# A change to a kernel

A Trainium2 kernel in raw Bass. Each change is traced through the code before it is run; then its result is given, and at the end why.

## The inputs

From the reference program:

~~~python
kernel_name = 'mk_adj_preln_d2_adj_64_eb52b3'
_drawn_inputs = setup_inputs
def setup_inputs(seed: int = 0):
    np.random.seed(seed)
    _w = jnp.asarray
    def _rec_inputs():
        import jax
        import jax.numpy as jnp
        _gk = jax.random.key(seed)
        x = -0.006082 + 1.001 * jax.random.normal(jax.random.fold_in(_gk, 1), (128, 128, 64), jnp.float32)
        _a = jax.random.bernoulli(jax.random.fold_in(_gk, 2), 0.0625, (128, 128, 128))
        _a = jnp.logical_or(_a, jnp.swapaxes(_a, -1, -2))
        _a = jnp.logical_or(_a, jnp.eye(128, dtype=bool))
        _af = _a.astype(jnp.float32)
        _af = _af * jax.random.uniform(jax.random.fold_in(_gk, 3), (128, 128, 128), jnp.float32, 0.05, 4.42607)
        adj = _af
        return x, adj
    x, adj = _rec_inputs()
    def _L0_gnn_setup():
        import jax, jax.numpy as jnp
        import numpy as np
        key = jax.random.key(seed)
        ks = jax.random.split(key, 6)
        B, N, F, H, O = (2, 512, 64, 192, 64)
        x = jax.random.normal(ks[0], (B, N, F), dtype=jnp.float32)
        adj = jax.random.normal(ks[1], (B, N, N), dtype=jnp.float32)
        W1 = jax.random.normal(ks[2], (2 * F, H), dtype=jnp.float32) * (1.0 / np.sqrt(2 * F))
        b1 = jax.random.normal(ks[3], (H,), dtype=jnp.float32) * 0.02
        W2 = jax.random.normal(ks[4], (H, O), dtype=jnp.float32) * (1.0 / np.sqrt(H))
        b2 = jax.random.normal(ks[5], (O,), dtype=jnp.float32) * 0.02
        return {'x': x, 'adj': adj, 'W1': W1, 'b1': b1, 'W2': W2, 'b2': b2}
    _L0_gnn_all = _L0_gnn_setup()
    _L0_gnn_in = {k: v for k, v in _L0_gnn_all.items() if k in ('W1', 'b1', 'W2', 'b2', )}
    del _L0_gnn_all
    def _L1_gnn_setup():
        import jax, jax.numpy as jnp
        import numpy as np
        B, N, F_IN, F_OUT = (32, 2048, 64, 64)
        key = jax.random.key(seed)
        k1, k2, k3 = jax.random.split(key, 3)
        vertices = jax.random.normal(k1, (B, N, F_IN), dtype=jnp.float32)
        g_mat = jax.random.uniform(k2, (B, N, N), dtype=jnp.float32)
        W = jax.random.normal(k3, (F_OUT, F_IN), dtype=jnp.float32) * (1.0 / np.sqrt(F_IN))
        return {'vertices': vertices, 'g_mat': g_mat, 'W': W}
    _L1_gnn_all = _L1_gnn_setup()
    _L1_gnn_in = {k: v for k, v in _L1_gnn_all.items() if k in ('W', )}
    del _L1_gnn_all
    return {
        "x": x,
        "adj": adj,
        "L0_gnn_W1": _L0_gnn_in["W1"],
        "L0_gnn_b1": _L0_gnn_in["b1"],
        "L0_gnn_W2": _L0_gnn_in["W2"],
        "L0_gnn_b2": _L0_gnn_in["b2"],
        "L1_gnn_W": _L1_gnn_in["W"],
    }
def setup_inputs(seed=0):
    import zlib
    import numpy as np
    out = dict(_drawn_inputs(seed))
    spreads = {}
    factors = {}
    for name, (base, spread) in spreads.items():
        noise = np.random.default_rng([zlib.crc32(name.encode()), seed]).standard_normal(out[name].shape)
        drawn = base * np.exp(spread * noise) if base else spread * noise
        out[name] = jnp.asarray(drawn.astype(out[name].dtype))
    for name, factor in factors.items():
        out[name] = (out[name] * factor).astype(out[name].dtype)
    return out
~~~

## The kernel

This version passes the check below. Parts that the changes do not touch are left out, as marked.

~~~python
from contextlib import ExitStack
import concourse.bass as bass
from concourse import mybir
F32 = mybir.dt.float32
F16 = mybir.dt.float16
I32 = mybir.dt.int32
ALU = mybir.AluOpType
ACT = mybir.ActivationFunctionType
AX_X = mybir.AxisListType.X
EPS = 1e-5
SLOTS = 4
BANKS = 2
PER_BANK = SLOTS // BANKS
RING = 3
REGULAR = 4
# ... lines 16 to 21 stand in the diff
STORE = 4
def gnn_kernel(nc, x, adjT, W1a, W1b, b1, W2, b2, W3T, IDENT, BEFORE, COUNT, out):
    N, B, F = x.shape
    H = W1a.shape[1]
    O = W2.shape[1]
    H2 = H - N
# ... lines 28 to 33 stand in the diff
    assert BODY % 2 == 0 and CHUNKS * BODY % RING == 0 and REGULAR * BODY // 2 % HOT_RING == 0 and HOT_RING == REGULAR + 2 and 1 << SHIFT == SLOTS and QUADS + 2 <= RING * BANKS
    with ExitStack() as ctx:
        def sb(name, shape, dt=F32):
            return ctx.enter_context(nc.sbuf_tensor(name, shape, dt))
        def sem(name):
            return ctx.enter_context(nc.semaphore(name))
        x_all = sb("x_all", [N, B, F])
        adj_all = sb("adj_all", [N, B, N])
        mask_all = sb("mask_all", [N, B, N], F16)
        code_kj = mask_all
        code_jk = sb("code_jk", [N, B, N], F16)
        w_pq = sb("w_pq", [F + 1, 2 * H])
        w2a = sb("w2a", [N, O])
        w2b = sb("w2b", [H2, O])
        w3t = sb("w3t", [F, O])
        b2_rows = sb("b2_rows", [N, O])
        ident = sb("ident", [N, N])
        loop_codes = sb("loop_codes", [N, SLOTS])
        to_scale = sb("to_scale", [N, 4])
        to_scale_i = to_scale[:, :].bitcast(I32)
# ... lines 54 to 60 stand in the diff
        shift1 = sb("shift1", [N, B])
        deg = sb("deg", [N, B])
# ... lines 63 to 68 stand in the diff
        P = sb("P", [N, 2, H])
        PQ = sb("PQ", [N, 2, 2, 2 * H], F16)
        onehot_space = sb("onehot_space", [N, HOT_RING, SLOTS, N])
        onehot = onehot_space[:, :, :, :].bitcast(F16).rearrange("p c s (g n) -> p c s g n", g=2)
        scratch = onehot_space[:, :, :, :].rearrange("p c s n -> p (c s n)")
        stats1 = scratch[:, 0:6 * B].rearrange("p (b k) -> p b k", k=6)
        mom = scratch[:, 6 * B:10 * B].rearrange("p (k b) -> p k b", b=B)
        rows = scratch[:, 10 * B:11 * B]
        fits = scratch[:, 11 * B:12 * B]
        too_many = scratch[:, 12 * B:13 * B]
        edges_i = scratch[:, 13 * B:14 * B].bitcast(I32)
        rows_i = scratch[:, 14 * B:15 * B].bitcast(I32)
        owned = scratch[:, 15 * B:16 * B]
        upto = scratch[:, 16 * B:17 * B]
        before = scratch[:, 17 * B:18 * B]
        count = scratch[:, 18 * B:19 * B]
# ... lines 85 to 94 stand in the diff
        relu_row = sb("relu_row", [N, BANKS, ROW])
        hmT = sb("hmT", [N, 2, N])
        bias = sb("bias", [N, F])
# ... lines 98 to 103 left out
        h2 = sb("h2", [N, F])
        aggT = sb("aggT", [F, N])
        ring = ctx.enter_context(nc.psum_tensor("ring", [N, RING, BANKS, 512], F32))
# ... lines 107 to 118 stand in the diff
        codes_summed = sem("codes_summed")
        code_kj_ready = sem("code_kj_ready")
        code_jk_ready = sem("code_jk_ready")
        largest_ready = sem("largest_ready")
        largest_seen = sem("largest_seen")
        rows_counted = sem("rows_counted")
        fits_ready = sem("fits_ready")
# ... lines 126 to 131 stand in the diff
        pool_step = sem("pool_step")
        h1_ready = sem("h1_ready")
        transposed = sem("transposed")
        mixed = sem("mixed")
# ... lines 136 to 146 stand in the diff
        seeded = sem("seeded")
        gathered = sem("gathered")
        summed = sem("summed")
# ... lines 150 to 170 left out
        aggT_ready = sem("aggT_ready")
        y_ready = sem("y_ready")
# ... lines 173 to 181 stand in the diff
                    step(t * BODY + u, u)
            for b in range(rounds * BODY, B + TAIL):
                step(b, b % BODY)
        def exists(b):
            return not isinstance(b, int) or 0 <= b < B
        def place(u, i):
            return (CHUNKS * u + i) % RING
# ... lines 189 to 193 left out
        def any_loops(eng):
            return eng.snap(load(eng, 0, B - 1) + load(eng, 1, B - 1))
# ... lines 196 to 198 left out
        def wait_apart(eng, semaphore, value):
            if not isinstance(value, int):
                eng.reg_mov(until[eng.engine], value)
                eng.wait_ge(weights_ready, 1)
                value = until[eng.engine]
            eng.wait_ge(semaphore, value)
# ... lines 205 to 224 stand in the diff
                sp.dma_start(out[:, b, :], x_all[:, b, :]).then_inc(stored, 16)
            sp.wait_ge(stored, 16 * B // STORE)
        @block.tensor
        def _(pe):
            def codes(g):
                pe.wait_ge(mask_ready, g + 1)
                for q in range(QUADS):
                    quad = g * QUADS + q
                    later = not isinstance(g, int) or g > 0
                    if later:
                        pe.wait_ge(code_kj_ready, quad - QUADS + 1)
                    nc.tensor.matmul(bank[q], coder, mask_all[:, bass.ds(QUAD * quad, QUAD), :], start=True, stop=True)
                    if q >= 2 or later:
                        pe.wait_ge(code_jk_ready, quad - 2 + 1)
                    for i in range(QUAD):
# ... lines 240 to 265 stand in the diff
                    for part in range(2):
                        last = nc.tensor.matmul(dst, hot(s), parts[:, part, H:2 * H], start=False, stop=(part == 1),
                                                skip_group_check=True)
                return last
            def step(b, u):
                main = exists(b)
                parts = PQ[:, u % 2]
                for i in range(CHUNKS):
                    if main:
                        if i == 0:
                            pe.wait_ge(pq_ready, b + 1)
                        if i < REGULAR:
# ... lines 278 to 302 stand in the diff
                        elif exists(b):
                            pe.wait_ge(pq_ready, b + 1)
                        if exists(b + 1):
                            pe.wait_ge(h1T_ready, b + 2)
                            last = nc.tensor.matmul(pq_ps, h1T[:, :], w_pq[:, :], start=True, stop=True)
# ... lines 308 to 316 left out
                    if i == 3:
# ... lines 318 to 329 left out
                        if exists(b - 3):
                            pe.wait_ge(h2_ready, b - 2)
                            last = nc.tensor.matmul(aggT_ps, h2[:, :], adj_all[:, b - 3, :], start=True, stop=True)
                        if exists(b + 2) or exists(b - 1) or exists(b - 3):
                            last.then_inc(transposed, 1)
                if main:
                    with nc.tensor.If(some_loops > 0):
                        first, n = load(nc.tensor, 0, b), load(nc.tensor, 1, b)
                        with nc.tensor.If(n > 0):
                            with nc.tensor.Fori(0, n) as k:
# ... lines 340 to 348 stand in the diff
                    b = bass.ds(QUAD * quad, QUAD)
                    wait_apart(act, codes_summed, quad + 1)
                    nc.scalar.copy(code_kj[:, b, :], bank[q].rearrange("p (b j) -> p b j", b=QUAD)).then_inc(code_kj_ready, 1)
                    nc.scalar.copy(code_jk[:, b, :], bank[QUADS + q % 2].rearrange("p (b k) -> p b k", b=QUAD)).then_inc(code_jk_ready, 1)
# ... lines 353 to 379 stand in the diff
                            act.wait_ge(mixed, b + 1)
                        nc.scalar.copy(h1T[0:F, :], h1T_ps).then_inc(h1T_ready, 1)
                    if i == 0 and exists(b - 2):
# ... lines 383 to 386 left out
                        nc.scalar.copy(hmT[0:H2, 1, :], hmT_ps[1]).then_inc(hmT_ready, 1)
                    if i == 0 and exists(b - 4):
# ... lines 389 to 391 left out
                        nc.scalar.copy(aggT[:, :], aggT_ps).then_inc(aggT_ready, 1)
                    if i == 1 and exists(b - 1):
                        act.wait_ge(gathered, b * CHUNKS)
                        if exists(b - 2):
                            act.wait_ge(transposed, b + 2)
                        nc.scalar.activation(relu_row[:, :, :], ring[:, place(u, -1), :, 0:ROW], ACT.Relu).then_inc(relu_row_ready, 1)
                    if i == 2 and main:
                        act.wait_ge(rows_summed, b + 2)
                        if exists(b - 1):
                            act.wait_ge(onehot_row_ready, b)
# ... lines 402 to 417 stand in the diff
                            act.wait_ge(transposed, b + 2)
                        nc.scalar.activation(h2[:, :], x_all[:, b - 3, :], ACT.Relu, bias=shift2[:, k:k + 1],
                                             scale=rstd2[:, k:k + 1]).then_inc(h2_ready, 1)
                    if i == 4 and exists(b + 3):
                        if exists(b + 1):
                            act.wait_ge(transposed, b + 2)
                        nc.scalar.activation(h1[:, (u + 1) % 2, :], x_all[:, b + 3, :], ACT.Relu, bias=shift1[:, bass.ds(b + 3, 1)],
                                             scale=rstd1[:, bass.ds(b + 3, 1)]).then_inc(h1_ready, 1)
                if main:
                    with nc.scalar.If(some_loops > 0):
                        first, n = load(nc.scalar, 0, b), load(nc.scalar, 1, b)
                        with nc.scalar.If(n > 0):
                            act.wait_ge(summed, b * REGULAR + 3)
                            with nc.scalar.Fori(0, n) as k:
                                wait_apart(act, loop_summed, first + k + 1)
# ... lines 433 to 438 stand in the diff
            done = [0]
            def chain(ins):
                done[0] += 1
                ins.then_inc(dve_step, 1)
                dve.wait_ge(dve_step, done[0])
# ... lines 444 to 450 stand in the diff
            dve.wait_ge(consts_in, 16 * N_CONSTS)
            nc.vector.tensor_scalar(w_pq[0:F, H:2 * H], w1b, -1.0, None, ALU.mult)
            nc.vector.tensor_tensor(w_pq[0:F, 0:H], w_pq[0:F, 0:H], w1b, ALU.add)
# ... lines 454 to 460 stand in the diff
            nc.vector.tensor_reduce(to_scale[0:1, 1:2], post[0:1, 0:F + 1], AX_X, ALU.max).then_inc(largest_ready, 1)
            dve.wait_ge(largest_seen, 2)
            chain(nc.vector.tensor_copy(to_scale[:, 2:3], post[:, N:N + 1]))
            exponent = 1 << 23
            chain(nc.vector.tensor_scalar(to_scale_i[:, 3:4], to_scale_i[:, 2:3], 255 * exponent, None, ALU.bitwise_and))
            chain(nc.vector.tensor_scalar(to_scale_i[:, 3:4], to_scale_i[:, 3:4], float((127 - 100) * exponent), None, ALU.max))
            nc.vector.tensor_scalar(to_scale_i[:, 2:3], to_scale_i[:, 3:4], -1.0, float((2 * 127 + 8) * exponent), ALU.mult, ALU.add)
            chain(nc.vector.tensor_scalar(to_scale_i[:, 3:4], to_scale_i[:, 3:4], float(-8 * exponent), None, ALU.add))
# ... lines 469 to 494 stand in the diff
            nc.vector.tensor_copy(deg[:, :], edges_i)
            chain(nc.vector.tensor_scalar(rows_i, edges_i, float(SLOTS - 1 - COVERED), 0.0, ALU.add, ALU.max))
            chain(nc.vector.tensor_scalar(rows_i, rows_i, SHIFT, None, ALU.arith_shift_right))
# ... lines 498 to 524 stand in the diff
                for i in range(CHUNKS):
                    k = i if u % 2 == 0 else i - 1 + REGULAR
                    if (i > 0 if u % 2 else i < REGULAR) and exists(b - u % 2 + 2):
                        for s in range(k % 2 * 2, k % 2 * 2 + 2):
                            last = hot((b - u % 2) // 2 + 1, u - u % 2 + 2, k // 2, s)
                        if k % 2:
                            last.then_inc(onehot_ready, 1)
                    if main and i < REGULAR:
# ... lines 533 to 536 left out
                        else:
                            dve.wait_ge(summed, b * REGULAR + i)
# ... lines 539 to 555 stand in the diff
                            last = nc.vector.tensor_scalar(onehot_row[:, s, :], code_row[:, :], 2.0 * (COVERED + s) + 1.0, None,
                                                           ALU.is_equal)
                        last.then_inc(onehot_row_ready, 1)
                    if i == 3 and exists(b - 2):
# ... lines 560 to 570 stand in the diff
                        nc.vector.bn_stats(stats2[:, :], x_all[:, b - 2, :]).then_inc(stats2_ready, 1)
                    if i == 4 and exists(b - 4):
                        dve.wait_ge(mixed, b + 2)
                        nc.vector.tensor_tensor(x_all[:, b - 4, :], x_all[:, b - 4, :], out2_ps, ALU.add).then_inc(y_ready, 1)
# ... lines 575 to 584 stand in the diff
                        with nc.vector.If(n > 0):
                            with nc.vector.Fori(0, n) as k:
                                edges = bass.ds(k * SLOTS + COVERED, SLOTS)
                                wait_apart(dve, summed, b * REGULAR + REGULAR)
                                dve.wait_ge(gathered, b * CHUNKS + CHUNKS)
                                nc.vector.tensor_scalar(loop_codes[:, :], count_h[:, edges], 2.0, 1.0, ALU.mult,
                                                        ALU.add).then_inc(loop_codes_ready, 1)
                                wait_apart(dve, loop_codes_ready, first + k + 1)
                                for s in range(SLOTS):
                                    last = nc.vector.tensor_scalar(onehot_row[:, s, :], code_kj[:, b, :],
                                                                   loop_codes[:, s:s + 1], None, ALU.is_equal)
                                last.then_inc(onehot_loop_ready, 1)
# ... lines 597 to 613 stand in the diff
                        pool.wait_ge(loop_summed, load(nc.gpsimd, 0, b - 1) + load(nc.gpsimd, 1, b - 1) + 1)
                    pool.wait_ge(summed, b * REGULAR)
                    half = acc[:, (u + 1) % 2, 0, :]
                    nc.gpsimd.tensor_tensor(half, half, acc[:, (u + 1) % 2, 1, :], ALU.add).then_inc(half_ready, 1)
                    pool.wait_ge(half_ready, b)
                    nc.gpsimd.tensor_tensor(half[:, 0:H], half[:, 0:H], half[:, H:2 * H], ALU.add).then_inc(hm_ready, 1)
                if exists(b - 3):
                    k = (u + 1) % 2
                    wait_apart(pool, mv_ready, b - 2)
                    nc.gpsimd.tensor_scalar(ve2[:, :], mv[:, k, 1:2], EPS, None, ALU.add).then_inc(ve2_ready, 1)
                    pool.wait_ge(ve2_ready, b - 2)
                    if exists(b - 4):
                        pool.wait_ge(norm2_ready, b - 3)
                    if exists(b - 5):
                        pool.wait_ge(h2_ready, b - 4)
                    nc.gpsimd.tensor_tensor(rstd2[:, k:k + 1], ve2[:, :], half_power[:, :], ALU.pow).then_inc(rstd2_ready, 1)
                    pool.wait_ge(rstd2_ready, b - 2)
                    nc.gpsimd.tensor_tensor(neg2[:, :], mv[:, k, 0:1], rstd2[:, k:k + 1], ALU.mult).then_inc(neg2_ready, 1)
                    wait_apart(pool, neg2_ready, b - 2)
                    nc.gpsimd.tensor_scalar(shift2[:, k:k + 1], neg2[:, :], -1.0, None, ALU.mult).then_inc(norm2_ready, 1)
                if exists(b - 1):
                    pool.wait_ge(relu_row_ready, b)
                    half = relu_row[:, 0, :]
# ... lines 637 to 642 stand in the diff
                        pool.wait_ge(xb_ready, b - 1)
                    nc.gpsimd.tensor_tensor(bias[:, :], b2_rows[:, :], deg[:, bass.ds(b - 1, 1)].broadcast_to([N, F]),
# ... lines 645 to 650 stand in the diff
    import concourse.bacc as bacc
    from concourse.bass_utils import run_bass_kernel_spmd
    F = x.shape[2]
    N = x.shape[1]
# ... lines 655 to 675 left out
~~~

## The check

Each version is built for the chip and then run in the instruction-level simulator with its race detector on. The run must end, and the outputs must be finite and agree with the reference within bounds. A version can fail by a data race, a semaphore race, a deadlock, NaN or inf, wrong values, a read of memory that it has not written, or a refusal by the build. The simulator fills memory that was never written with NaN and refuses most reads of bytes that still belong to an earlier tile. The race detector takes semaphore waits and drains, with what follows from them, as order. Queue order serves between TensorE's matmuls and transposes, except in the row-tile case below; on another engine it does not order a compute instruction's write after an earlier compute instruction's read, whatever the distance. It also counts as data races, when nothing orders them, two engines on one PSUM bank and 32-partition quadrant, reads included; two matmuls from different row tiles of one tiling mode into one bank and quadrant; and two Pool instructions in which different Q7 cores both read or both write the same 16 partitions, the cores being counted from each operand's start partition. A wait on an engine's compute instruction covers its earlier compute instructions. Most reads of SBUF or PSUM bytes last written under another tensor's name are refused, padding included.

## Change 1, to the kernel above

~~~diff
--- before.py
+++ after.py
@@ -16,6 +16,7 @@
 CHUNKS = REGULAR + 1
 COVERED = REGULAR * SLOTS
 PARTS = 8
+GROUP = 2
 QUAD = 4
 HOT_RING = 6
 BODY = 6
@@ -28,6 +29,7 @@
     ROW = PER_BANK * H
     PER_PART = B // PARTS
     QUADS = PER_PART // QUAD
+    GROUPS = PARTS // GROUP
     LOOPED = (N - COVERED) // SLOTS
     SHIFT = SLOTS.bit_length() - 1
     assert N == 128 and B == N and F == O and N < H <= 256 and ROW <= 512 and 2 * H + 2 * O <= 512 and 4 * N <= 512
@@ -54,7 +56,8 @@
         ones_row = sb("ones_row", [1, N])
         ident_h = sb("ident_h", [N, N], F16)
         count_h = sb("count_h", [N, N], F16)
-        back = sb("back", [N, N], F16)
+        ones_h = sb("ones_h", [1, N], F16)
+        count_off = sb("count_off", [1, N], F16)
         ones = sb("ones", [N, N])
         half_power = sb("half_power", [N, 1])
         rstd1 = sb("rstd1", [N, B])
@@ -63,6 +66,7 @@
         loops = sb("loops", [1, 2, B], I32)
         first_row = sb("first_row", [N, B])
         end_row = sb("end_row", [N, B])
+        first_code = sb("first_code", [N, B], F16)
         spare = sb("spare", [N, B])
         h1 = sb("h1", [N, 2, F])
         h1T = sb("h1T", [F + 1, N])
@@ -85,10 +89,9 @@
         w1b = scratch[0:F, 19 * B:19 * B + H]
         coder = scratch[:, 21 * B:22 * B].bitcast(F16)[:, 0:N]
         onehot_row = sb("onehot_row", [N, SLOTS, N], F16)
-        owner = sb("owner", [N, N], F16)
-        nth = sb("nth", [N, N], F16)
-        by_row = sb("by_row", [N, 2, H + N])
-        P_row, ownerT = by_row[:, :, 0:H], by_row[:, :, H:H + N]
+        from_first = sb("from_first", [N, N], F16)
+        owner = sb("owner", [N, 2, N], F16)
+        ownerT = sb("ownerT", [N, 2, N])
         code_row = sb("code_row", [N, N], F16)
         start = sb("start", [N, ROW])
         acc = sb("acc", [N, 2, BANKS, ROW])
@@ -107,12 +110,13 @@
         prep = ctx.enter_context(nc.psum_tensor("prep", [N, 512], F32))
         post = ctx.enter_context(nc.psum_tensor("post", [N, 512], F32))
         bank = [ring[:, k // BANKS, k % BANKS, :] for k in range(RING * BANKS)]
+        tables = bank[-1].rearrange("p (k b) -> p k b", b=B)
         pq_ps, out1_ps, out2_ps = prep[:, 0:2 * H], prep[:, 2 * H:2 * H + O], prep[:, 2 * H + O:2 * H + 2 * O]
         hmT_ps = (post[:, 0:N], post[0:H2, N:2 * N])
         h1T_ps, aggT_ps = post[0:F, 2 * N:3 * N], post[0:F, 3 * N:4 * N]
-        code_row_ps, by_row_ps = post[:, 0:N], post[:, N:2 * N + H]
+        code_row_ps, ownerT_ps = post[:, 0:N], post[:, N:2 * N]
         consts_in = sem("consts_in")
-        x_in = sem("x_in")
+        x_in = [sem(f"x_in{g}") for g in range(PARTS)]
         adj_in = [sem(f"adj_in{g}") for g in range(PARTS)]
         weights_ready = sem("weights_ready")
         mask_ready = sem("mask_ready")
@@ -126,6 +130,8 @@
         owned_ready = sem("owned_ready")
         owned_sums = sem("owned_sums")
         tables_ready = sem("tables_ready")
+        ring_ready = sem("ring_ready")
+        stats1_ready = sem("stats1_ready")
         moments_ready = sem("moments_ready")
         norm1_ready = sem("norm1_ready")
         dve_step = sem("dve_step")
@@ -136,11 +142,11 @@
         h1T_ready = sem("h1T_ready")
         p_ready = sem("p_ready")
         pq_ready = sem("pq_ready")
+        p_part_ready = sem("p_part_ready")
         start_ready = sem("start_ready")
         onehot_ready = sem("onehot_ready")
         from_ready = sem("from_ready")
         owner_ready = sem("owner_ready")
-        nth_ready = sem("nth_ready")
         rows_summed = sem("rows_summed")
         rows_ready = sem("rows_ready")
         onehot_row_ready = sem("onehot_row_ready")
@@ -173,9 +179,12 @@
         stored = sem("stored")
         HEAD, TAIL = 3, 4
         N_CONSTS = 10
+        def lead(step):
+            for b in range(-HEAD, 0):
+                step(b, b % BODY)
         def graphs(eng, step):
-            for b in range(-HEAD, BODY):
-                step(b, b % BODY)
+            for b in range(BODY):
+                step(b, b)
             rounds = (B - HEAD) // BODY
             with eng.Fori(1, rounds) as t:
                 for u in range(BODY):
@@ -205,20 +214,10 @@
         block = ctx.enter_context(nc.Block())
         @block.sync
         def _(sp):
-            def load_part(g):
+            for g in range(PARTS):
                 b = slice(g * PER_PART, (g + 1) * PER_PART)
                 sp.dma_start(adj_all[:, b, :], adjT[:, b, :]).then_inc(adj_in[g], 16)
-            with nc.allow_non_contiguous_dma("small weights"):
-                for dst, src in ((before, BEFORE), (ident[:, :], IDENT), (count, COUNT),
-                                 (w_pq[0:F, 0:H], W1a), (w1b, W1b), (w_pq[F:F + 1, 0:H], b1)):
-                    sp.dma_start(dst, src).then_inc(consts_in, 16)
-                load_part(0)
-                for dst, src in ((w2a[:, :], W2[0:N, :]), (w2b[:, :], W2[N:H, :]), (w3t[:, :], W3T),
-                                 (b2_rows[:, :], b2.partition_broadcast(N))):
-                    sp.dma_start(dst, src).then_inc(consts_in, 16)
-            sp.dma_start(x_all[:, :, :], x).then_inc(x_in, 16)
-            for g in range(1, PARTS):
-                load_part(g)
+                sp.dma_start(x_all[:, b, :], x[:, b, :]).then_inc(x_in[g], 16)
             with sp.Fori(0, B // STORE) as t:
                 sp.wait_ge(y_ready, t * STORE + STORE)
                 b = bass.ds(t * STORE, STORE)
@@ -240,26 +239,15 @@
                         mask = mask_all[:, QUAD * quad + i, :]
                         last = nc.tensor.matmul(bank[QUADS + q % 2][:, i * N:(i + 1) * N], mask, coder, start=True, stop=True)
                     last.then_inc(codes_summed, 1)
+            codes(0)
             pe.wait_ge(largest_ready, 1)
             nc.tensor.matmul(post[0:1, 0:F + 1], to_scale[0:F + 1, 0:1], ident[0:F + 1, 0:F + 1], start=True,
                              stop=True).then_inc(largest_seen, 1)
             pe.wait_ge(largest_ready, 2)
             nc.tensor.matmul(post[:, N:N + 1], ones_row[:, :], to_scale[0:1, 1:2], start=True, stop=True).then_inc(largest_seen, 1)
-            codes(0)
             with pe.Fori(1, PARTS) as g:
                 codes(g)
-            pe.wait_ge(code_kj_ready, B // QUAD)
-            pe.wait_ge(code_jk_ready, B // QUAD)
-            for k in range(RING * BANKS):
-                nc.tensor.matmul(bank[k], coder, code_jk[:, 0:QUAD, :], start=True, stop=True)
-            pe.wait_ge(rows_counted, 1)
-            nc.tensor.matmul(post[:, 0:B], ones[:, :], rows, start=True, stop=True)
-            nc.tensor.matmul(post[:, N:2 * N], rows, ones[:, :], start=True, stop=True).then_inc(rows_summed, 1)
-            pe.wait_ge(owned_ready, 1)
-            nc.tensor.matmul(prep[:, 0:B], upto, owned, start=True, stop=True)
-            nc.tensor.matmul(prep[:, N:2 * N], too_many, before, start=True, stop=True).then_inc(owned_sums, 1)
-            pe.wait_ge(tables_ready, 1)
-            some_loops = any_loops(nc.tensor)
+            pe.wait_ge(weights_ready, 2)
             def gather(to, parts, hot):
                 for s in range(SLOTS):
                     dst = ring[:, to, s // PER_BANK, s % PER_BANK * H:(s % PER_BANK + 1) * H]
@@ -278,25 +266,32 @@
                             if u % 2 == 0:
                                 pe.wait_ge(onehot_ready, b * (REGULAR // 2) + i + 1)
                             hot = lambda s: onehot[:, hot_place(u // 2, i), s, u % 2, :]
+                            pe.wait_ge(seeded, b * REGULAR + i + 1)
                         else:
+                            pe.wait_ge(p_part_ready, b + 1)
+                            pe.wait_ge(summed, b * REGULAR + 2)
+                            for bank_ in range(BANKS):
+                                for part in range(2):
+                                    nc.tensor.matmul(ring[:, place(u, i), bank_, 0:ROW].rearrange("p (s h) -> p s h", h=H),
+                                                     owner[:, u % 2, :],
+                                                     parts[:, part, 0:H].unsqueeze(1).broadcast_to([N, PER_BANK, H]),
+                                                     start=(part == 0), stop=False, skip_group_check=True)
                             pe.wait_ge(onehot_row_ready, b + 1)
                             hot = lambda s: onehot_row[:, s, :]
-                        pe.wait_ge(seeded, b * CHUNKS + i + 1)
                         gather(place(u, i), parts, hot).then_inc(gathered, 1)
                     if i == 0 and main:
-                        pe.wait_ge(nth_ready, b + 1)
+                        pe.wait_ge(owner_ready, b + 1)
                         if exists(b - 4):
                             pe.wait_ge(aggT_ready, b - 3)
                         elif exists(b - 2):
                             pe.wait_ge(hmT_ready, b - 1)
                         else:
                             pe.wait_ge(h1T_ready, b + 2)
-                        nc.tensor.matmul(code_row_ps, code_jk[:, b, :], owner[:, :], start=True, stop=False)
-                        nc.tensor.matmul(code_row_ps, back[:, :], nth[:, :], start=False, stop=True)
-                        for part in range(2):
-                            nc.tensor.matmul(by_row_ps[:, 0:H], owner[:, :], parts[:, part, 0:H], start=(part == 0), stop=(part == 1))
-                        nc.tensor.matmul(by_row_ps[:, H:H + N], owner[:, :], ident_h[:, :], start=True,
-                                         stop=True).then_inc(rows_summed, 1)
+                        own = owner[:, u % 2, :]
+                        nc.tensor.matmul(code_row_ps, code_jk[:, b, :], own, start=True, stop=False)
+                        nc.tensor.matmul(code_row_ps, first_code[:, bass.ds(b, 1)].broadcast_to([N, N]), own, start=False, stop=False)
+                        nc.tensor.matmul(code_row_ps, ones_h[:, :], count_off[:, :], start=False, stop=True)
+                        nc.tensor.matmul(ownerT_ps, own, ident_h[:, :], start=True, stop=True).then_inc(rows_summed, 1)
                     if i == 1:
                         if exists(b - 5):
                             pe.wait_ge(y_ready, b - 4)
@@ -340,9 +335,29 @@
                                 pe.wait_ge(onehot_loop_ready, first + k + 1)
                                 pe.wait_ge(loop_seeded, first + k + 1)
                                 gather(place(u, CHUNKS), parts, lambda s: onehot_row[:, s, :]).then_inc(loop_gathered, 1)
+            lead(step)
+            pe.wait_ge(code_kj_ready, B // QUAD)
+            pe.wait_ge(code_jk_ready, B // QUAD)
+            for k in range(RING * BANKS - 1):
+                nc.tensor.matmul(bank[k], ident_h[:, :], code_jk[:, 0:QUAD, :], start=True, stop=True)
+            pe.wait_ge(rows_counted, 1)
+            nc.tensor.matmul(tables[:, 0, :], ones[:, :], rows, start=True, stop=True)
+            nc.tensor.matmul(tables[:, 1, :], rows, ones[:, :], start=True, stop=True).then_inc(rows_summed, 1)
+            pe.wait_ge(owned_ready, 1)
+            nc.tensor.matmul(tables[:, 2, :], upto, owned, start=True, stop=True)
+            nc.tensor.matmul(tables[:, 3, :], too_many, before, start=True, stop=True).then_inc(owned_sums, 1)
+            pe.wait_ge(tables_ready, 1)
+            nc.tensor.matmul(bank[-1], ident_h[:, :], code_jk[:, 0:QUAD, :], start=True, stop=True).then_inc(ring_ready, 1)
+            some_loops = any_loops(nc.tensor)
             graphs(nc.tensor, step)
         @block.scalar
         def _(act):
+            with nc.allow_non_contiguous_dma("small weights"):
+                for dst, src in ((w_pq[0:F, 0:H], W1a), (w1b, W1b), (w_pq[F:F + 1, 0:H], b1),
+                                 (before, BEFORE), (ident[:, :], IDENT), (count, COUNT),
+                                 (w2a[:, :], W2[0:N, :]), (w2b[:, :], W2[N:H, :]), (w3t[:, :], W3T),
+                                 (b2_rows[:, :], b2.partition_broadcast(N))):
+                    act.dma_start(dst, src).then_inc(consts_in, 16)
             def codes(g):
                 for q in range(QUADS):
                     quad = g * QUADS + q
@@ -353,27 +368,22 @@
             codes(0)
             with nc.scalar.Fori(1, PARTS) as g:
                 codes(g)
-            act.wait_ge(norm1_ready, 1)
-            act.wait_ge(tables_ready, 1)
-            some_loops = any_loops(nc.scalar)
             def seed(to, src):
                 dst = ring[:, to, :, 0:ROW].rearrange("p a (s h) -> p a s h", h=H)
                 return nc.scalar.copy(dst, src.unsqueeze(1).unsqueeze(1).broadcast_to([N, BANKS, PER_BANK, H]))
             def step(b, u):
                 main = exists(b)
                 for i in range(CHUNKS):
-                    if main:
+                    if main and i < REGULAR:
                         if i == 0:
                             act.wait_ge(p_ready, b + 1)
                         if i in (0, 1) and exists(b - 1):
                             act.wait_ge(summed, b * REGULAR - 1 + i)
                         if i == 2 and exists(b - 1):
                             act.wait_ge(relu_row_ready, b)
-                        if i in (3, 4):
-                            act.wait_ge(summed, b * REGULAR + i - 2)
-                        if i == 4:
-                            act.wait_ge(rows_ready, b + 1)
-                        seed(place(u, i), P[:, u % 2, :] if i < REGULAR else P_row[:, u % 2, :]).then_inc(seeded, 1)
+                        if i == 3:
+                            act.wait_ge(summed, b * REGULAR + 1)
+                        seed(place(u, i), P[:, u % 2, :]).then_inc(seeded, 1)
                     if i == 0 and exists(b + 1):
                         act.wait_ge(transposed, b + 2)
                         if main:
@@ -402,16 +412,15 @@
                         nc.scalar.copy(code_row[:, :], code_row_ps)
                         if exists(b - 2):
                             act.wait_ge(transposed, b + 2)
-                        nc.scalar.copy(by_row[:, u % 2, :], by_row_ps).then_inc(rows_ready, 1)
+                        nc.scalar.copy(ownerT[:, u % 2, :], ownerT_ps).then_inc(rows_ready, 1)
                     if i == 3 and exists(b + 1):
                         act.wait_ge(mixed, b + 2)
                         if exists(b - 1):
                             act.wait_ge(gathered, b * CHUNKS)
                         nc.scalar.copy(PQ[:, (u + 1) % 2, 0, :], pq_ps)
-                        if exists(b - 1):
-                            act.wait_ge(start_ready, b)
                         nc.scalar.copy(P[:, (u + 1) % 2, :], pq_ps[:, 0:H]).then_inc(p_ready, 1)
-                    if i == 3 and exists(b - 3):
+                        nc.scalar.activation(start[:, 0:H], pq_ps[:, 0:H], ACT.Relu, scale=spare[:, bass.ds(b + 1, 1)]).then_inc(start_ready, 1)
+                    if i == 4 and exists(b - 3):
                         k = (u + 1) % 2
                         wait_apart(act, norm2_ready, b - 2)
                         if exists(b - 4):
@@ -433,6 +442,12 @@
                                 seed(place(u, CHUNKS), P[:, u % 2, :]).then_inc(loop_seeded, 1)
                             wait_apart(act, loop_summed, first + n + 1)
                             act.reg_mov(until[act.engine], first + n)
+            act.wait_ge(norm1_ready, 1)
+            lead(step)
+            act.wait_ge(norm1_ready, GROUPS)
+            act.wait_ge(tables_ready, 1)
+            act.wait_ge(ring_ready, 1)
+            some_loops = any_loops(nc.scalar)
             graphs(nc.scalar, step)
         @block.vector
         def _(dve):
@@ -444,7 +459,7 @@
             nc.vector.memset(ones[:, :], 1.0)
             nc.vector.memset(ones_row[:, :], 1.0)
             nc.vector.memset(half_power[:, :], -0.5)
-            nc.vector.memset(back[:, :], -2.0 * SLOTS)
+            nc.vector.memset(ones_h[:, :], 1.0)
             nc.vector.memset(start[:, :], 0.0)
             nc.vector.memset(h1T[F:F + 1, :], 1.0).then_inc(loop_summed, 1)
             nc.vector.memset(w_pq[F:F + 1, H:2 * H], 0.0)
@@ -454,7 +469,13 @@
             nc.vector.tensor_tensor(upto, before, ident[:, :], ALU.add)
             nc.vector.scalar_tensor_tensor(coder, before, 2.0, ident[:, :], ALU.mult, ALU.add)
             nc.vector.tensor_scalar(count_h[:, :], count, 1.0, None, ALU.mult)
+            nc.vector.tensor_scalar(count_off[:, :], count[0:1, :], -2.0 * SLOTS, None, ALU.mult)
             nc.vector.tensor_scalar(ident_h[:, :], ident[:, :], 1.0, None, ALU.mult).then_inc(weights_ready, 1)
+            def mask(g):
+                b = slice(g * PER_PART, (g + 1) * PER_PART)
+                dve.wait_ge(adj_in[g], 16)
+                nc.vector.tensor_scalar(mask_all[:, b, :], adj_all[:, b, :], 0.0, None, ALU.is_gt).then_inc(mask_ready, 1)
+            mask(0)
             dve.wait_ge(weights_ready, 1)
             nc.vector.tensor_reduce(to_scale[0:F + 1, 0:1], w_pq[:, :], AX_X, ALU.max, apply_absolute_value=True).then_inc(largest_ready, 1)
             dve.wait_ge(largest_seen, 1)
@@ -469,26 +490,25 @@
             nc.vector.tensor_scalar(w_pq[:, :], w_pq[:, :], to_scale[0:F + 1, 2:3], None, ALU.mult)
             nc.vector.tensor_scalar(w2a[:, :], w2a[:, :], to_scale[:, 3:4], None, ALU.mult)
             nc.vector.tensor_scalar(w2b[:, :], w2b[:, :], to_scale[0:H2, 3:4], None, ALU.mult).then_inc(weights_ready, 1)
+            m_even, m_odd, s_even, s_odd = (stats1[:, :, k] for k in (1, 4, 2, 5))
             for g in range(PARTS):
-                b = slice(g * PER_PART, (g + 1) * PER_PART)
-                dve.wait_ge(adj_in[g], 16)
-                nc.vector.tensor_scalar(mask_all[:, b, :], adj_all[:, b, :], 0.0, None, ALU.is_gt).then_inc(mask_ready, 1)
-                if g == 0:
-                    dve.wait_ge(x_in, 16)
-                with nc.vector.Fori(0, QUADS) as q:
-                    for i in range(QUAD):
-                        b = g * PER_PART + q * QUAD + i
-                        last = nc.vector.bn_stats(stats1[:, b, :], x_all[:, b, :])
-                    last.then_inc(moments_ready, 1)
-            dve.wait_ge(moments_ready, B // QUAD)
-            m_even, m_odd, s_even, s_odd = (stats1[:, :, k] for k in (1, 4, 2, 5))
-            nc.vector.tensor_tensor(mom[:, 0, :], m_even, m_odd, ALU.add)
-            nc.vector.tensor_tensor(mom[:, 1, :], m_even, m_odd, ALU.subtract)
-            chain(nc.vector.tensor_tensor(mom[:, 2, :], s_even, s_odd, ALU.add))
-            nc.vector.tensor_scalar(mom[:, 0, :], mom[:, 0, :], 0.5, None, ALU.mult)
-            nc.vector.tensor_scalar(mom[:, 2, :], mom[:, 2, :], 1.0 / F, EPS, ALU.mult, ALU.add)
-            chain(nc.vector.scalar_tensor_tensor(mom[:, 3, :], mom[:, 1, :], 0.25, mom[:, 1, :], ALU.mult, ALU.mult))
-            nc.vector.tensor_tensor(mom[:, 3, :], mom[:, 3, :], mom[:, 2, :], ALU.add).then_inc(moments_ready, 1)
+                if g > 0:
+                    mask(g)
+                dve.wait_ge(x_in[g], 16)
+                for b in range(g * PER_PART, (g + 1) * PER_PART):
+                    last = nc.vector.bn_stats(stats1[:, b, :], x_all[:, b, :])
+                if g % GROUP < GROUP - 1:
+                    continue
+                last.then_inc(stats1_ready, 1)
+                dve.wait_ge(stats1_ready, g // GROUP + 1)
+                b = slice((g - GROUP + 1) * PER_PART, (g + 1) * PER_PART)
+                nc.vector.tensor_tensor(mom[:, 0, b], m_even[:, b], m_odd[:, b], ALU.add)
+                nc.vector.tensor_tensor(mom[:, 1, b], m_even[:, b], m_odd[:, b], ALU.subtract)
+                chain(nc.vector.tensor_tensor(mom[:, 2, b], s_even[:, b], s_odd[:, b], ALU.add))
+                nc.vector.tensor_scalar(mom[:, 0, b], mom[:, 0, b], -0.5, None, ALU.mult)
+                nc.vector.tensor_scalar(mom[:, 2, b], mom[:, 2, b], 1.0 / F, EPS, ALU.mult, ALU.add)
+                chain(nc.vector.scalar_tensor_tensor(mom[:, 3, b], mom[:, 1, b], 0.25, mom[:, 1, b], ALU.mult, ALU.mult))
+                nc.vector.tensor_tensor(mom[:, 3, b], mom[:, 3, b], mom[:, 2, b], ALU.add).then_inc(moments_ready, 1)
             dve.wait_ge(code_jk_ready, B // QUAD)
             chain(nc.vector.tensor_scalar(edges_i, code_jk[:, :, N - 1], 1.0, None, ALU.add))
             chain(nc.vector.tensor_scalar(edges_i, edges_i, 1, None, ALU.arith_shift_right))
@@ -498,27 +518,29 @@
             nc.vector.tensor_copy(rows, rows_i).then_inc(rows_counted, 1)
             dve.wait_ge(rows_summed, 1)
             dve.wait_ge(rows_counted, 1)
-            chain(nc.vector.tensor_scalar(fits, post[:, 0:B], float(N), None, ALU.is_le))
-            nc.vector.tensor_scalar(too_many, post[:, N:2 * N], float(N), None, ALU.is_gt)
+            chain(nc.vector.tensor_scalar(fits, tables[:, 0, :], float(N), None, ALU.is_le))
+            nc.vector.tensor_scalar(too_many, tables[:, 1, :], float(N), None, ALU.is_gt)
             nc.vector.tensor_tensor(owned, rows, fits, ALU.mult).then_inc(owned_ready, 1)
             dve.wait_ge(owned_ready, 1)
             chain(nc.vector.scalar_tensor_tensor(spare[:, :], owned, -float(SLOTS), deg[:, :], ALU.mult, ALU.add))
             chain(nc.vector.scalar_tensor_tensor(spare[:, :], fits, float(SLOTS * LOOPED), spare[:, :], ALU.mult, ALU.add))
-            chain(nc.vector.tensor_scalar(spare[:, :], spare[:, :], -float(COVERED + SLOTS * LOOPED), 1.0 / BANKS, ALU.add, ALU.mult))
+            chain(nc.vector.tensor_scalar(spare[:, :], spare[:, :], -float(COVERED + SLOTS * LOOPED), -1.0 / BANKS, ALU.add, ALU.mult))
             nc.vector.tensor_scalar(loops[0:1, 1, :], fits[0:1, :], -float(LOOPED), float(LOOPED), ALU.mult, ALU.add)
             dve.wait_ge(owned_sums, 1)
-            nc.vector.tensor_scalar(loops[0:1, 0, :], prep[0:1, N:2 * N], float(LOOPED), None, ALU.mult)
-            nc.vector.tensor_copy(end_row[:, :], prep[:, 0:B])
-            nc.vector.tensor_tensor(first_row[:, :], prep[:, 0:B], owned, ALU.subtract).then_inc(tables_ready, 1)
+            nc.vector.tensor_scalar(loops[0:1, 0, :], tables[0:1, 3, :], float(LOOPED), None, ALU.mult)
+            nc.vector.tensor_copy(end_row[:, :], tables[:, 2, :])
+            chain(nc.vector.tensor_tensor(first_row[:, :], tables[:, 2, :], owned, ALU.subtract))
+            nc.vector.tensor_scalar(first_code[:, :], first_row[:, :], 2.0 * SLOTS, None, ALU.mult).then_inc(tables_ready, 1)
             dve.wait_ge(tables_ready, 1)
-            dve.wait_ge(norm1_ready, 1)
+            dve.wait_ge(norm1_ready, GROUPS)
             some_loops = any_loops(nc.vector)
             def hot(pair, u, i, s):
                 return nc.vector.tensor_scalar(onehot[:, hot_place(u // 2, i), s, :, :], code_kj[:, bass.ds(2 * pair, 2), :],
                                                2.0 * (SLOTS * i + s) + 1.0, None, ALU.is_equal)
             def consume(u, to, first):
                 so_far = start[:, :].unsqueeze(1).broadcast_to([N, BANKS, ROW]) if first else acc[:, u % 2]
-                return nc.vector.scalar_tensor_tensor(acc[:, u % 2], ring[:, to, :, 0:ROW], 0.0, so_far, ALU.max, ALU.add)
+                return nc.vector.scalar_tensor_tensor(acc[:, u % 2], ring[:, to, :, 0:ROW], 0.0, so_far, ALU.max,
+                                                      ALU.subtract if first else ALU.add)
             def step(b, u):
                 main = exists(b)
                 at = bass.ds(b + 1, 1)
@@ -539,17 +561,11 @@
                         dve.wait_ge(gathered, b * CHUNKS + i + 1)
                         consume(u, place(u, i), i == 0).then_inc(summed, 1)
                     if i == 0 and exists(b + 1):
-                        if main:
-                            dve.wait_ge(rows_summed, b + 2)
-                        nc.vector.tensor_scalar(nth[:, :], count_h[:, :], first_row[:, at], None, ALU.is_ge).then_inc(from_ready, 1)
+                        nc.vector.tensor_scalar(from_first[:, :], count_h[:, :], first_row[:, at], None, ALU.is_ge).then_inc(from_ready, 1)
                     if i == 1 and exists(b + 1):
                         dve.wait_ge(from_ready, b + 2)
-                        nc.vector.scalar_tensor_tensor(owner[:, :], count_h[:, :], end_row[:, at], nth[:, :], ALU.is_lt,
+                        nc.vector.scalar_tensor_tensor(owner[:, (u + 1) % 2, :], count_h[:, :], end_row[:, at], from_first[:, :], ALU.is_lt,
                                                        ALU.mult).then_inc(owner_ready, 1)
-                    if i == 2 and exists(b + 1):
-                        dve.wait_ge(owner_ready, b + 2)
-                        nc.vector.scalar_tensor_tensor(nth[:, :], count_h[:, :], first_row[:, at], owner[:, :], ALU.subtract,
-                                                       ALU.mult).then_inc(nth_ready, 1)
                     if i == 2 and main:
                         dve.wait_ge(rows_ready, b + 1)
                         for s in range(SLOTS):
@@ -560,11 +576,11 @@
                         dve.wait_ge(xb_ready, b - 1)
                         dve.wait_ge(mixed, b + 2)
                         if exists(b + 1):
-                            dve.wait_ge(p_ready, b + 2)
+                            dve.wait_ge(start_ready, b + 2)
                         nc.vector.tensor_tensor(x_all[:, b - 2, :], x_all[:, b - 2, :], out1_ps, ALU.add).then_inc(x1_ready, 1)
                     if i == 3 and exists(b + 1):
-                        dve.wait_ge(p_ready, b + 2)
-                        nc.vector.tensor_tensor(PQ[:, (u + 1) % 2, 1, :], pq_ps, PQ[:, (u + 1) % 2, 0, :],
+                        dve.wait_ge(start_ready, b + 2)
+                        nc.vector.tensor_tensor(PQ[:, (u + 1) % 2, 1, H:2 * H], pq_ps[:, H:2 * H], PQ[:, (u + 1) % 2, 0, H:2 * H],
                                                 ALU.subtract).then_inc(pq_ready, 1)
                     if i == 3 and exists(b - 2):
                         wait_apart(dve, x1_ready, b - 1)
@@ -575,10 +591,6 @@
                     if i == 4 and exists(b - 2):
                         wait_apart(dve, stats2_ready, b - 1)
                         nc.vector.bn_aggr(mv[:, u % 2, :], stats2[:, :]).then_inc(mv_ready, 1)
-                    if i == 4 and exists(b + 1):
-                        dve.wait_ge(p_ready, b + 2)
-                        nc.vector.tensor_scalar(start[:, 0:H], P[:, (u + 1) % 2, :], 0.0, spare[:, at], ALU.max,
-                                                ALU.mult).then_inc(start_ready, 1)
                 if main:
                     with nc.vector.If(some_loops > 0):
                         first, n = load(nc.vector, 0, b), load(nc.vector, 1, b)
@@ -597,17 +609,17 @@
                                 dve.wait_ge(loop_summed, first + k + 1)
                                 dve.wait_ge(loop_gathered, first + k + 1)
                                 consume(u, place(u, CHUNKS), False).then_inc(loop_summed, 1)
+            lead(step)
             graphs(nc.vector, step)
         @block.gpsimd
         def _(pool):
-            pool.wait_ge(moments_ready, B // QUAD + 1)
-            nc.gpsimd.tensor_tensor(rstd1[:, :], mom[:, 3, :], half_power[:, :].broadcast_to([N, B]), ALU.pow).then_inc(pool_step, 1)
-            pool.wait_ge(pool_step, 1)
-            nc.gpsimd.tensor_tensor(shift1[:, :], mom[:, 0, :], rstd1[:, :], ALU.mult).then_inc(pool_step, 1)
-            pool.wait_ge(pool_step, 2)
-            nc.gpsimd.tensor_scalar(shift1[:, :], shift1[:, :], -1.0, None, ALU.mult).then_inc(norm1_ready, 1)
-            pool.wait_ge(tables_ready, 1)
-            some_loops = any_loops(nc.gpsimd)
+            for g in range(GROUPS):
+                b = slice(g * GROUP * PER_PART, (g + 1) * GROUP * PER_PART)
+                pool.wait_ge(moments_ready, g + 1)
+                nc.gpsimd.tensor_tensor(rstd1[:, b], mom[:, 3, b], half_power[:, :].broadcast_to([N, GROUP * PER_PART]),
+                                        ALU.pow).then_inc(pool_step, 1)
+                pool.wait_ge(pool_step, g + 1)
+                nc.gpsimd.tensor_tensor(shift1[:, b], mom[:, 0, b], rstd1[:, b], ALU.mult).then_inc(norm1_ready, 1)
             def step(b, u):
                 if exists(b - 1):
                     with nc.gpsimd.If(some_loops > 0):
@@ -637,6 +649,10 @@
                     nc.gpsimd.tensor_tensor(half, half, relu_row[:, 1, :], ALU.add).then_inc(half_row_ready, 1)
                     pool.wait_ge(half_row_ready, b)
                     nc.gpsimd.tensor_tensor(half[:, 0:H], half[:, 0:H], half[:, H:2 * H], ALU.add).then_inc(hm_row_ready, 1)
+                if exists(b + 1):
+                    pool.wait_ge(p_ready, b + 2)
+                    nc.gpsimd.tensor_tensor(PQ[:, (u + 1) % 2, 1, 0:H], P[:, (u + 1) % 2, :], PQ[:, (u + 1) % 2, 0, 0:H],
+                                            ALU.subtract).then_inc(p_part_ready, 1)
                 if exists(b - 1):
                     wait_apart(pool, h1_ready, b)
                     if exists(b - 2):
@@ -645,6 +661,9 @@
                                             ALU.mult).then_inc(bias_ready, 1)
                     wait_apart(pool, bias_ready, b)
                     nc.gpsimd.tensor_tensor(x_all[:, b - 1, :], x_all[:, b - 1, :], bias[:, :], ALU.add).then_inc(xb_ready, 1)
+            lead(step)
+            pool.wait_ge(tables_ready, 1)
+            some_loops = any_loops(nc.gpsimd)
             graphs(nc.gpsimd, step)
 def kernel(x, adj, L0_gnn_W1, L0_gnn_b1, L0_gnn_W2, L0_gnn_b2, L1_gnn_W):
     import numpy as np
~~~

### Trace

1. The hunks, in order.
   - GROUP=2 gives GROUPS=4.
   - New tensors are ones_h, count_off, first_code, from_first, owner in two halves, and ownerT. back, nth, by_row and P_row go.
   - tables names bank[5], and ownerT_ps sits in post.
   - x_in becomes eight semaphores; ring_ready, stats1_ready and p_part_ready are new.
   - graphs is split into lead (b=-3..-1) and the rest.
   - sync loads adj and x by parts; ACT loads the constants.
   - PE runs codes(0) early, seeds chunk 4 with owner matmuls, and runs lead before the tables.
   - ACT seeds only four chunks, writes start scaled by spare, and runs lead before its tables wait.
   - DVE computes masks by part and moments by group, computes the tables from bank 5, flips the sign of spare, and drops the nth writes and its per-graph start write.
   - Pool computes norm1 by group and writes the low half of PQ part 1, with its lead before its tables wait.

2. Early work. Does codes(0) before the `largest` matmuls close a cycle? PE needs mask_ready 1, and DVE issues mask(0) after waiting only for the constants and adj_in[0]. ACT issues ten DMAs and then its codes. DVE waits on largest_seen after mask(0), so there is no cycle. coder and ident_h precede mask_ready's increment on DVE, so PE's wait covers them.

3. Bank 5. B=128 gives tables four 128-column fields, 512 fp32, one bank. PE waits for code_kj_ready 32 and code_jk_ready 32, so ACT has left all six banks. Fields 0 and 1 are written and rows_summed rises. DVE reads both before owned_ready. PE writes fields 2 and 3 after owned_ready, and DVE reads them after owned_sums. Each start=True clears bits and keeps data, as the Trainium skill's PSUM page states. The final write of bank 5 follows tables_ready, and ACT's seeds follow ring_ready. This suspicion is answered.

4. Chunk 4's slot. place gives (5u+4)%3. The slot's previous user is chunk 1 of the same graph, consumed when summed reaches 4b+2. PE waits for exactly `b * REGULAR + 2`. For b=0 that is slot 1, count 2; for b=50 it is 202; for b=127 it is 510. The first owner matmul clears the bank's bits and writes 2*192=384 columns, the second part adds, and the gather adds. Columns 0..383 keep their bits set for later ACT seeds. ACT's counts are now 4b+i+1, matching PE's wait. The i=3 seed waits for 4b+1, which frees chunk 0's slot.

5. PQ and P. Is Pool's new write ordered? Lead b=-1 waits for p_ready 1 and raises p_part_ready to 1, which PE's graph 0 needs. At b=50 Pool waits for p_ready 52. ACT wrote that P only after gathered reached 250, which covers graph 49's chunk 4, itself behind p_part_ready 50. The overwritten halves are therefore free. SBUF fp32 and fp16 operands on Pool involve no PSUM. DVE reads pq_ps after start_ready, so ACT's third read of prep does not meet DVE in that bank.

6. code_row. The owned terms give code + 8*first - 8*row, the old value. An unowned row gives -8*row, at most 0, against compared values from 33 upward, so it matches nothing. Magnitudes up to 1016 in multiples of 8 are exact in fp16. owner has two halves, so ident_h and chunk 4 reads of graph b do not meet the write for b+1. The half's reuse for graph b+1 follows gathered waits that DVE has passed for graph b's first chunk, and those PE instructions come after graph b-1's chunk 4.

7. start. ACT writes `start[:, 0:H]` for graph b+1 at i==3. DVE's read for graph b is in chunk 0's consume, and ACT waited for summed 4b+1 at its i==3 seed. DVE's next read comes after its start_ready wait. The sign is consistent: spare is now nonnegative, relu(P*spare) equals relu(P)*spare, and consume subtracts it.

8. Who writes spare before ACT reads it? The new read is `scale=spare[:, bass.ds(b + 1, 1)]`. Its first trip is lead b=-1, u=5, i==3, exists(0) true, reading spare[:,0]. ACT's order is `act.wait_ge(norm1_ready, 1)`, `lead(step)`, and only then `act.wait_ge(tables_ready, 1)`. Before the read it waits for mixed 1; exists(b-1) is false, so no gathered wait.

9. Is mixed 1 an indirect order after spare? PE raises it in its own lead, behind weights_ready 2 and h1T_ready 1. h1T comes from h1, which comes from norm1 group 0. DVE raised moments_ready 1 for that after part 1. DVE first writes spare much later: after all eight parts, rows_counted, `dve.wait_ge(rows_summed, 1)` and owned_ready. PE increments rows_summed only after `lead(step)`. So mixed 1 is issued before DVE can even write spare. No memset of spare is printed in the preamble, and the constants' hunk touches other tensors. PE lines 308 to 316 are left out, but a tables wait there would stop PE before its own rows_summed and hang.

10. Is the reverse order, read before write, enforced? DVE's spare writes follow PE's rows matmul, which waits for h1T, h1, code copies and rows_counted. None of those ACT increments comes after the start activation: its start_ready is awaited by DVE only in DVE's lead, later than the tables. So ACT's read of spare[:,0] and DVE's three writes have no semaphore path either way. The first value read is normally the never-written fill.

11. Scratch. DVE, in its lead b=-2 and b=-1, writes onehot pair 0 over stats1, mom, rows, too_many and owned. It waited for norm1_ready 4, owned_sums 1 and code_jk_ready 32, which cover Pool and PE readers. The dummy matmuls now use ident_h rather than coder, so no late reader remains.

12. Weighing. The spare read in ACT's lead is unordered with DVE's writes on every schedule. A read of the never-written fill there would stem from the same access. With the race detector on, the forecast is a data race on spare, ahead of the NaN or unwritten-read label. No other fault was met.

Verdict before the run: it fails with a data race (chance of passing: 6 in 100).

### Result

The version read memory that it had not written, or went out of bounds.

~~~text
RuntimeError: Attempt to read data for sbuf tensor spare (id: 32) accessed memory that's uninitialized
~~~

## Trying a fix

Steps 8 and 9 found this fault. The message's tensor `spare` is the `scale=spare[:, bass.ds(b + 1, 1)]` operand that ACT reads at b=-1. A repair must put only that read behind `tables_ready` 1, after `p_ready`, which lets Pool proceed.

~~~diff
--- before.py
+++ after.py
@@ -420,4 +420,6 @@
                         nc.scalar.copy(PQ[:, (u + 1) % 2, 0, :], pq_ps)
                         nc.scalar.copy(P[:, (u + 1) % 2, :], pq_ps[:, 0:H]).then_inc(p_ready, 1)
+                        if not main:
+                            act.wait_ge(tables_ready, 1)
                         nc.scalar.activation(start[:, 0:H], pq_ps[:, 0:H], ACT.Relu, scale=spare[:, bass.ds(b + 1, 1)]).then_inc(start_ready, 1)
                     if i == 4 and exists(b - 3):
~~~

DVE raises `tables_ready` after its last write of `spare`, so the wait orders every read. The new risk is a deadlock. The printed part of PE's lead needs h1T and h1, which ACT makes before this point, and then PE forms the tables; DVE forms them before its own lead, and Pool's groups precede its lead. No cycle appears, though PE's left-out lines and faults that the early stop hid keep some doubt. Chance of passing: 80 in 100.

The patched version passed the check.

The pass confirms that the read now follows DVE's writes and that no deadlock arises; the patched version was not run on a chip. The patch cures the fault. "must put only that read behind `tables_ready` 1" is too narrow: ACT's `h1` write for graph 2, at i==4 of the same step, now waits too, and that overlap is given up. A semaphore raised after the last `spare` write would also serve.

## Why change 1 failed

Before one engine reads an operand that another engine writes, the write must have been made and semaphore waits or drains, direct or through other engines, must order the read after it; the check's text and the code give this rule. In the earlier kernel DVE wrote `spare` and later read it itself, after `dve.wait_ge(tables_ready, 1)`. The Trainium skill's architecture page calls unsynchronised engine access a real hazard. On a chip, stale SBUF bytes could scale graph 0's `start` (not run).

The trace in hindsight. Steps 8 and 9 found the right read, but step 12 went wrong: "With the race detector on, the forecast is a data race on spare, ahead of the NaN or unwritten-read label." It assumed that an unordered pair would be reported before the read itself was refused. Step 9 already placed `mixed` 1 before DVE can write `spare`. DVE then still has `fits`, `too_many` and `owned` to compute, while ACT has only two copies before its read. The likely first event is therefore a read with no write before it, and the check's text treats that as a failure of its own.

Step 12's "on every schedule" holds for the missing order; that the read comes first is likely by timing and not enforced, as step 10 says. The patched version passed with one added wait, which agrees with step 12's "No other fault was met."

To carry over. When a prologue is moved ahead of a wait and gains a new operand, find that operand's first writer and compare it with the prologue's first trip. If the read is likely to come before any write, forecast an unwritten read even when the pair is also unordered.
